# Three relational graph layers, attention mixing, feed-forward and top-two expert routing

A Trainium2 kernel in raw Bass, and a series of changes to it. Each change is traced through the code, then its result is given.

The kernel handles nodes in `NW` windows of `WIN` = 125, in four phases. Each of the first three phases transposes a window and multiplies it by all relation weights through `products`, and the result goes to a DRAM table. In each of the last three phases GPSIMD gathers table rows edge by edge, the vector engine builds one-hot matrices from `targets` and `nodes_now`, and `scatter` on the tensor engine uses them to sum the rows into `ps_out`. The last phase runs the experts of window `prev` (`up`, `Gelu`, `down`, `take`) while the window `cur` is scattered and normalised, with `router` giving the combine weights. Each engine has its own instruction stream, and counting semaphores such as `onehot_ready`, `act_done` and `rexp_ready` order them, instructions of one engine included.

## The inputs

The reference program's inputs, by name, type and shape:

~~~text
x: float32 [6250, 256]
src: int32 [206250]
dst: int32 [206250]
edge_type_8: int32 [206250]
L0_gnn_weights: float32 [3, 8, 256, 256]
L0_gnn_roots: float32 [3, 256, 256]
L0_gnn_biases: float32 [3, 256]
L0_mix_ln1_g: float32 [256]
L0_mix_ln1_b: float32 [256]
L0_mix_Wx: float32 [256, 256]
L0_mix_bx: float32 [256]
L0_mix_Wq: float32 [32, 4]
L0_mix_Wk: float32 [32, 4]
L0_mix_Wv: float32 [32, 32]
L0_mix_Wo: float32 [256, 256]
L0_mix_bo: float32 [256]
L0_mix_ln2_g: float32 [256]
L0_mix_ln2_b: float32 [256]
L0_mix_W1: float32 [256, 1024]
L0_mix_b1: float32 [1024]
L0_mix_W2: float32 [1024, 256]
L0_mix_b2: float32 [256]
L0_ffn_router_w: float32 [8, 256]
L0_ffn_w1: float32 [8, 256, 256]
L0_ffn_b1: float32 [8, 256]
L0_ffn_w2: float32 [8, 256, 256]
L0_ffn_b2: float32 [8, 256]
~~~

## The kernel

This version passes the check below. Parts that the changes do not touch are left out, as marked.

~~~python
import numpy as np
import concourse.bass as bass
from concourse import mybir
from concourse.alu_op_type import AluOpType as ALU
from contextlib import ExitStack
FP32 = mybir.dt.float32
I32 = mybir.dt.int32
U32 = mybir.dt.uint32
ACT = mybir.ActivationFunctionType
AX = mybir.AxisListType
EPS = 1e-5
WIN = 125
WIN_A = 112
TILE = 128
TILES = 2
RING = 14
UNIT = 2
GROUP_A = 7
def gps_program(nc, t):
    nodes, D = t["x"].shape
    edges = t["src"].shape[0]
    R = t["L0_gnn_weights"].shape[1]
    ROWS = R + 1
    K = D // 128
    NW = nodes // WIN
    assert nodes % WIN == 0 and NW % 2 == 0
    body_edges = TILE * TILES * RING
    BODIES = -(-edges // body_edges)
    CHUNKS = BODIES * RING
# ... lines 30 to 32 left out
    UNITS = CHUNKS // UNIT
    NT = CHUNKS * TILES
    TB = -(-NT // 128)
# ... lines 36 to 39 left out
    H, DH = 8, 32
    KR = t["L0_mix_Wq"].shape[1]
    HK = H * KR
    FF = t["L0_mix_W1"].shape[1]
    FJ = FF // 128
    E = t["L0_ffn_w1"].shape[0]
    PADDED = 1 << 20
    QK = 4 * KR
    BDW = 2 * QK + 128
    table = [nc.dram_tensor(f"table{l}", [nodes * ROWS, D], FP32).ap() for l in range(3)]
    table_nodes = [a.rearrange("(n r) d -> n (r d)", r=ROWS) for a in table]
    xn_dram = nc.dram_tensor("xn_scratch", [nodes, D], FP32).ap()
    res_dram = nc.dram_tensor("res_scratch", [nodes, D], FP32).ap()
    tile_ends_dram = nc.dram_tensor("tile_ends", [2, TB * 128], FP32).ap()
    with ExitStack() as ctx:
        ctx.enter_context(nc.allow_non_contiguous_dma(reason="a few vectors go to a feature a partition"))
        def sb(name, shape, dt=FP32):
            return ctx.enter_context(nc.sbuf_tensor(name, shape, dt))
        def sem(name):
            return ctx.enter_context(nc.semaphore(name))
        ident = sb("ident", [128, 128])
        iota_win = sb("iota_win", [128, WIN])
        win_base = sb("win_base", [128, NW])
        neg_half = sb("neg_half", [WIN, 1])
        zero_col = sb("zero_col", [128, 1])
        act_warm = sb("act_warm", [128, 1])
        ones_row = sb("ones_row", [HK, WIN])
        head_mask = sb("head_mask", [HK, D])
        iota_e = sb("iota_e", [WIN, E])
        gather_idx = sb("gather_idx", [128, TB * 128], I32)
        targets = sb("targets", [128, TB * 128])
        idx_now = sb("idx_now", [128, RING * TILES], U32)
# ... lines 72 to 74 left out
        W = sb("W", [128, K, ROWS * D])
# ... lines 76 to 102 left out
        VW = D + 1
# ... lines 104 to 121 left out
        fx = sb("fx", [WIN, D])
        r0 = [sb(f"r0_{i}", [WIN, D]) for i in range(2)]
        gT = sb("gT", [128, FJ, WIN])
        GB = FJ // K
        res_win = sb("res_win", [WIN, D])
        small = sb("small", [WIN, 16])
        newton = sb("newton", [WIN, 5])
        top8 = sb("top8", [WIN, 8])
        top8_idx = sb("top8_idx", [WIN, 8], U32)
        top_idx = sb("top_idx", [WIN, 2])
        probs = sb("probs", [WIN, E])
        pick = sb("pick", [WIN, 2, E])
        combine = sb("combine", [WIN, E])
        combT = sb("combT", [E, WIN])
        acc = [sb(f"acc{i}", [WIN, D]) for i in range(2)]
        NB_INTS = NW + 3
# ... lines 138 to 140 left out
        PREP = TB * 128
# ... lines 142 to 147 left out
        SP_ = max(n for n in range(1, 129) if edges % n == 0)
# ... lines 149 to 160 left out
        def ps(name, shape):
            return ctx.enter_context(nc.psum_tensor(name, shape, FP32))
# ... lines 163 to 246 left out
            def __init__(self, s, eng):
                self.s, self.eng, self.n = s, eng, 0
            def __call__(self, ins, base=0):
                self.n += 1
                ins.then_inc(self.s, 1)
                self.eng.wait_ge(self.s, base + self.n)
        EDGE_DMAS = (3 if full_blocks else 2) * 3 + 3
        N_MIX = 4 + 5 * K + FJ + 2 + 4 * 3 + 2 * E + 1
        def apart(eng):
            eng.sem_inc(waits_apart, 1)
        def stored_before(phase, turn):
            return turn * 32 + phase * 32 * (NW // 2)
        S_CHAIN, P2_CHAIN, P3_CHAIN, R_CHAIN = 4, 15, 13, 9
        block = ctx.enter_context(nc.Block())
        def read_int(eng, at, top):
            ap = bounds[0:1, bass.ds(at, 1)] if not isinstance(at, int) else bounds[0:1, at:at + 1]
            return eng.value_load(ap, min_val=0, max_val=top)
        LAST_TOP = (UNITS - 1) * NW
        def windows(eng, body, tail):
            body((0, 0, 0), None)
            with eng.Fori(0, NW // 2 - 1) as i:
                body((i * 2 + 1, 1, i), (i * 2, 0, i))
                body((i * 2 + 2, 0, i + 1), (i * 2 + 1, 1, i))
            last = (NW - 1, 1, NW // 2 - 1)
            body(last, (NW - 2, 0, NW // 2 - 1))
            tail(last)
        ORDER = (1, 0, 4, 2, 3)
        BANK = (0, 1, 2, 0, 1)
# ... lines 275 to 322 left out
        def _(pool):
# ... lines 324 to 360 left out
            for l in range(3):
                for i in range(2):
                    pool.wait_ge(table_stored[i], 32 * (NW // 2) * (l + 1))
                with pool.Fori(0, layer_turns) as i:
                    turn = pool.snap(layer_turns * l + i)
                    for s in range(RING):
                        if s in (0, GROUP_A):
                            pool.wait_ge(idx_loaded[int(s == GROUP_A)], turn * 16 + 16)
                        pool.wait_ge(slots_free, turn * RING + (s + 1))
                        apart(pool)
# ... lines 371 to 376 left out
        def _(act):
            def evac_y(phase, win, blocks):
                w, parity, turn = win
                T = w + phase * NW
                if 0 in blocks and not (phase == 0 and isinstance(w, int) and w < 2):
                    act.wait_ge(table_stored[parity], stored_before(phase, turn))
                for b in blocks:
                    act.wait_ge(y_done, T * 5 + (ORDER.index(b) + 1))
                    nc.scalar.copy(y_stage[parity][:, b * 2 * D:(b + 1) * 2 * D],
                                   ps_y[BANK[b]][0:WIN, 0:2 * D]).then_inc(y_evac_act, 1)
            def store_y(phase, win):
                w, parity, _ = win
                T = w + phase * NW
                act.wait_ge(y_evac_act, T * 3 + 3)
                act.wait_ge(y_evac_dve, T * 2 + 2)
                for p0, p1 in ((0, WIN_A), (WIN_A, WIN)):
                    act.dma_start(table_nodes[phase][bass.ds(w * WIN + p0, p1 - p0), :],
                                  y_stage[parity][p0:p1, :]).then_inc(table_stored[parity], 16)
            def copy_hT(phase, win):
                w, parity, _ = win
                act.wait_ge(tr_done, w + (phase * NW + 1))
                nc.scalar.copy(hT[parity][:, :, :], ps_tr[:, 0:K * WIN].rearrange("p (k n) -> p k n", k=K)
                               ).then_inc(hT_ready, 1)
            def rows(a, w):
                return a[bass.ds(w * WIN, WIN), :]
            def load_W(l):
                for k in range(K):
                    act.dma_start(W[:, k, 0:R * D].rearrange("p (r e) -> p r e", r=R),
                                  t["L0_gnn_weights"][l, :, k * 128:(k + 1) * 128, :]
                                  .rearrange("r p e -> p r e")).then_inc(W_loaded, 16)
                act.dma_start(W[:, :, R * D:ROWS * D],
                              t["L0_gnn_roots"][l].rearrange("(k p) e -> p k e", p=128)).then_inc(W_loaded, 16)
            act.dma_start(x_in[0][:, :], t["x"][0:WIN, :]).then_inc(x_loaded[0], 16)
            load_W(0)
            for l in range(3):
# ... lines 412 to 415 left out
            def mix(dst, src):
                nonlocal n_mix
                n_mix += 1
                act.dma_start(dst, src).then_inc(mix_loaded, 16)
# ... lines 420 to 439 left out
            def phase0(cur, prev):
                w, parity, turn = cur
                if not (isinstance(w, int) and w == NW - 1):
                    if prev:
                        act.wait_ge(xn_ready, w)
                    act.dma_start(x_in[1 - parity][:, :], rows(t["x"], w + 1)).then_inc(x_loaded[1 - parity], 16)
                act.wait_ge(xn_ready, w + 1)
                act.dma_start(rows(xn_dram, w), xn_in[parity][:, :]).then_inc(xn_stored[parity], 16)
                copy_hT(0, cur)
                if prev:
                    phase0_tail(prev)
            def phase0_tail(win):
                evac_y(0, win, (0, 2, 3))
                store_y(0, win)
# ... lines 454 to 460 left out
            def base_rows(l, w):
                return table_nodes[l][bass.ds(w * WIN, WIN), R * D:ROWS * D]
            def load_base(l, w, parity):
                act.dma_start(base_in[parity][:, :], base_rows(l, w)).then_inc(base_loaded[parity], 16)
            def phase1(cur, prev):
                w, parity, turn = cur
                load_base(0, w, parity)
                act.dma_start(xn_in[parity][:, :], rows(xn_dram, w)).then_inc(xn_loaded[parity], 16)
                act.wait_ge(xn_loaded[parity], turn * 16 + 16)
                nc.scalar.activation(xhat[:, :], xn_in[parity][:, :], ACT.Identity,
                                     scale=ln1_scale[:, bass.ds(w, 1)],
                                     bias=ln1_shift[:, bass.ds(w, 1)]).then_inc(xhat_ready, 1)
                act.wait_ge(out_done, w + 1)
                nc.scalar.activation(h_win[:, :], ps_out[0:WIN, 0:D], ACT.Relu).then_inc(h_ready, 1)
                act.wait_ge(mixT_done, w + 1)
                for k in range(K):
                    last = nc.scalar.activation(xhatT[:, k, :], ps_a[:, k * WIN:(k + 1) * WIN], ACT.Identity,
                                                scale=cols[:, 0, k:k + 1], bias=cols[:, 1, k:k + 1])
                last.then_inc(xhatT_ready, 1)
                if prev:
                    evac_y(1, prev, (0,))
                act.wait_ge(xm_done, w + 1)
                for k in range(K):
                    last = nc.scalar.activation(xmT[:, k, :], ps_b[:, k * WIN:(k + 1) * WIN], ACT.Identity,
                                                scale=1.0, bias=cols[:, 2, k:k + 1])
                last.then_inc(xmT_ready, 1)
                act.wait_ge(qkv_done, w + 1)
                nc.scalar.copy(v_all[:, bass.ds(w, 1), 0:D].rearrange("p w (c d) -> p (w c) d", c=K),
                               ps_c[0:WIN, 0:K * BDW].rearrange("p (c d) -> p c d", c=K)[:, :, 2 * QK:BDW]
                               ).then_inc(v_copied, 1)
                if prev:
                    evac_y(1, prev, (2, 3))
                    store_y(1, prev)
                copy_hT(1, cur)
            def phase1_tail(win):
                evac_y(1, win, (0, 2, 3))
                store_y(1, win)
# ... lines 498 to 500 left out
            act.wait_ge(mid_dve, 1)
            nc.scalar.activation(qk_all[:, :, 0:QK], qk_all[:, :, 0:QK], ACT.Exp).then_inc(mid_act, 1)
            act.wait_ge(mid_dve, 2)
            nc.scalar.activation(kexp[:, :, :], kexp[:, :, :], ACT.Exp).then_inc(mid_act, 1)
            act.wait_ge(y_done, 5 * 2 * NW)
            load_W(2)
# ... lines 507 to 510 left out
            def phase2(cur, prev):
# ... lines 512 to 514 left out
                load_base(1, w, parity)
                act.dma_start(xn_in[parity][:, :], rows(xn_dram, w)).then_inc(xn_loaded[parity], 16)
                act.dma_start(x_in[parity][:, :], rows(t["x"], w)).then_inc(x_loaded[parity], 16)
                act.wait_ge(out_done, w + (NW + 1))
                nc.scalar.activation(h_win[:, :], ps_out[0:WIN, 0:D], ACT.Relu).then_inc(h_ready, 1)
                act.wait_ge(qT_done, w + 1)
                nc.scalar.copy(qT[:, :], ps_a[0:HK, 0:WIN]).then_inc(qT_ready, 1)
                if prev:
                    gelus(prev)
# ... lines 524 to 534 left out
            def gelus(win):
                w = win[0]
                for j in range(FJ):
                    if j % 4 == 0:
                        act.wait_ge(ff_done, w * 2 + (j // 4 + 1))
                    bank = (ps_b, ps_c)[j // 4]
                    nc.scalar.activation(gT[:, j, :], bank[:, (j % 4) * WIN:(j % 4 + 1) * WIN], ACT.Gelu,
                                         bias=b1_col[:, j:j + 1]).then_inc(gelu_done, 1)
            def store_res(win):
                w = win[0]
                act.wait_ge(res_ready, w + 1)
                act.dma_start(rows(res_dram, w), res_win[:, :]).then_inc(res_stored, 16)
            def phase2_tail(win):
                gelus(win)
                evac_y(2, win, (0, 2, 3))
                store_y(2, win)
                store_res(win)
# ... lines 552 to 559 left out
            def phase3(cur, prev):
                w, parity, turn = cur
                load_base(2, w, parity)
                act.dma_start(xn_in[parity][:, :], rows(res_dram, w)).then_inc(xn_loaded[parity], 16)
                if prev:
                    copy_hT(3, prev)
                nc.scalar.activation(act_warm[:, :], zero_col[:, :], ACT.Exp)
                act.wait_ge(out_done, w + (2 * NW + 1))
                nc.scalar.activation(h_win[:, :], ps_out[0:WIN, 0:D], ACT.Tanh, scale=0.5).then_inc(tanh_ready, 1)
                if prev:
                    experts(prev)
            def experts(win):
                w, parity, _ = win
                act.wait_ge(lmax_ready, w + 1)
                nc.scalar.activation(probs[:, :], ps_a[0:WIN, 0:E], ACT.Exp, bias=small[:, 0:1],
                                     accum_out=small[:, 1:2]).then_inc(rexp_ready, 1)
                for e in range(E):
                    act.wait_ge(up_done, w * E + (e + 1))
                    if e >= GB:
                        act.wait_ge(down_done, w * E + (e - GB + 1))
                    for f in range(K):
                        last = nc.scalar.activation(gT[:, (e % GB) * K + f, :], ps_y[e % 3][:, f * WIN:(f + 1) * WIN],
                                                    ACT.Gelu, bias=b1e[:, e, f:f + 1])
                    last.then_inc(act_done, 1)
                    if e == 4:
                        act.wait_ge(combT_done, w + 1)
                        nc.scalar.copy(combT[:, :], ps_a[0:E, 256:256 + WIN]).then_inc(combT_ready, 1)
                act.wait_ge(acc_done, w * E + E)
                act.dma_start(rows(t["out"], w), acc[parity][:, :]).then_inc(out_stored[parity], 16)
            def phase3_tail(win):
                copy_hT(3, win)
                experts(win)
# ... lines 592 to 595 left out
        def _(dve):
            def evac_y(phase, win):
                w, parity, turn = win
                T = w + phase * NW
                if not (phase == 0 and isinstance(w, int) and w < 2):
                    dve.wait_ge(table_stored[parity], stored_before(phase, turn))
                dve.wait_ge(y_done, T * 5 + 1)
                nc.vector.tensor_copy(y_stage[parity][:, 2 * D:4 * D], ps_y[1][0:WIN, 0:2 * D]).then_inc(y_evac_dve, 1)
                dve.wait_ge(y_done, T * 5 + 3)
                nc.vector.tensor_tensor(y_stage[parity][:, R * D:ROWS * D], ps_y[1][0:WIN, 0:D],
                                        bias_bc[:, phase, :], ALU.add).then_inc(y_evac_dve, 1)
            def rsqrt(chain, done, var):
                v, bits, y, s = (newton[:, i:i + 1] for i in range(4))
                minus_half_v = newton[:, 4:5]
                nc.vector.tensor_scalar(minus_half_v, var, EPS, -0.5, ALU.add, ALU.mult)
                chain(nc.vector.tensor_scalar(v, var, EPS, None, ALU.add), done)
                chain(nc.vector.tensor_scalar(bits.bitcast(I32), v.bitcast(I32), 1, None,
                                              ALU.logical_shift_right), done)
                chain(nc.vector.tensor_scalar(y.bitcast(I32), bits.bitcast(I32), -1.0, float(0x5F3759DF),
                                              ALU.mult, ALU.add), done)
                for _ in range(3):
                    chain(nc.vector.scalar_tensor_tensor(out=s, in0=y, scalar=minus_half_v, in1=y,
                                                         op0=ALU.mult, op1=ALU.mult), done)
                    chain(nc.vector.scalar_tensor_tensor(out=y, in0=s, scalar=1.5, in1=y,
                                                         op0=ALU.add, op1=ALU.mult), done)
            once = Chain(prep_chain, dve)
            dve.wait_ge(edges_loaded, 16 * EDGE_DMAS)
            dve.wait_ge(consts_made, 5)
            nc.vector.scalar_tensor_tensor(out=prep_f, in0=prep_i, scalar=float(ROWS), in1=prep_t,
                                           op0=ALU.mult, op1=ALU.add)
            nc.vector.tensor_copy(prep_df, prep_d).then_inc(prep_ready, 1)
# ... lines 627 to 632 left out
            for i in range(2 * TB):
                b = i // 2
                dve.wait_ge(prep_tr, i + 1)
                dst = (gather_idx, targets)[i % 2]
                nc.vector.tensor_copy(dst[:, b * 128:(b + 1) * 128], ps_y[i % 2][:, 0:128]).then_inc(prep_ev, 1)
            dve.wait_ge(ends_loaded, 16)
            firsts = ends_bc[:, 0, :].rearrange("p (c j) -> p c j", j=TILES * UNIT)[:, :, 0]
# ... lines 640 to 659 left out
            def phase0(cur, prev):
# ... lines 661 to 668 left out
                chain(nc.vector.bn_aggr(mv[:, :], stats[:, :]), done)
                nc.vector.tensor_scalar(mv[:, 1:2], mv[:, 1:2], EPS, None, ALU.add).then_inc(var_ready, 1)
                dve.wait_ge(rstd_ready, w * 2 + 1)
                nc.vector.tensor_scalar(xn_in[parity][:, :], x_in[parity][:, :], mv[:, 0:1], rstd[:, :],
                                        ALU.subtract, ALU.mult).then_inc(xn_ready, 1)
                dve.wait_ge(xn_ready, w + 1)
                chain(nc.vector.bn_stats(stats[:, :], xn_in[parity][:, :]), done)
                apart(dve)
                chain(nc.vector.bn_aggr(mv[:, :], stats[:, :]), done)
                nc.vector.tensor_scalar(mv[:, 1:2], mv[:, 1:2], EPS, None, ALU.add).then_inc(var_ready, 1)
                dve.wait_ge(rstd_ready, w * 2 + 2)
                nc.vector.tensor_copy(ln1_scale[:, bass.ds(w, 1)], rstd[:, :])
                nc.vector.scalar_tensor_tensor(out=ln1_shift[:, bass.ds(w, 1)], in0=mv[:, 0:1], scalar=-1.0,
                                               in1=rstd[:, :], op0=ALU.mult, op1=ALU.mult).then_inc(ln1_ready, 1)
                assert chain.n == S_CHAIN
                if prev:
                    evac_y(0, prev)
            windows(dve, phase0, lambda win: evac_y(0, win))
            def onehot_unit(l, w, pos):
                n = dve.snap(((steps * l if l else 0) + pos + w) * UNIT)
                col = dve.snap((pos % UNITS) * (TILES * UNIT))
                for u in range(UNIT):
                    dve.wait_ge(onehot_used, n + (u + 1))
                    nc.vector.tensor_tensor(
                        onehot[u][:, :, :],
                        targets[:, bass.ds(col + u * TILES, TILES)].unsqueeze(2).broadcast_to([128, TILES, WIN]),
                        nodes_now[:, :].unsqueeze(1).broadcast_to([128, TILES, WIN]),
                        ALU.is_equal).then_inc(onehot_ready, 1)
            def first_onehots(l, w, first):
                if l or not (isinstance(w, int) and w == 0):
                    dve.wait_ge(onehot_ready, dve.snap(((steps * l if l else 0) + first + w) * UNIT))
                    apart(dve)
                nc.vector.tensor_scalar(nodes_now[:, :], iota_win[:, :], win_base[:, bass.ds(w, 1)], None,
                                        ALU.add).then_inc(nodes_set, 1)
                dve.wait_ge(nodes_set, w + (l * NW + 1))
                apart(dve)
                onehot_unit(l, w, first)
            steps = dve.snap(read_int(dve, NW - 1, LAST_TOP) + NW)
            def phase_windows(l, body, tail):
                first = dve.alloc_register(f"first_dve{l}")
                last = dve.alloc_register(f"last_dve{l}")
                dve.reg_mov(first, 0)
                dve.reg_mov(last, read_int(dve, 0, LAST_TOP))
                first_onehots(l, 0, 0)
                def bound(reg):
                    return dve.snap(reg, min_val=0, max_val=LAST_TOP)
                def whole(cur, prev):
                    w = cur[0]
                    with dve.Fori(bound(first) + 1, bound(last) + 1) as pos:
                        onehot_unit(l, w, pos)
                    def ahead():
                        if isinstance(w, int) and w == NW - 1:
                            return
                        following = read_int(dve, w + 1, LAST_TOP)
                        dve.reg_mov(first, last)
                        dve.reg_mov(last, following)
                        first_onehots(l, w + 1, bound(first))
                    body(cur, prev, ahead)
                windows(dve, whole, tail)
            def phase1(cur, prev, ahead):
                w = cur[0]
                if prev:
                    evac_y(1, prev)
                dve.wait_ge(qkv_done, w + 1)
                dve.wait_ge(v_copied, w + 1)
                nc.vector.tensor_copy(qk_all[:, bass.ds(w * K, K), :],
                                      ps_c[0:WIN, 0:K * BDW].rearrange("p (c d) -> p c d", c=K)[:, :, 0:2 * QK]
                                      ).then_inc(qk_copied, 1)
                ahead()
# ... lines 738 to 749 left out
            once(nc.vector.tensor_reduce(kmax[:, :], ps_a[0:HK, 0:WIN], axis=AX.X, op=ALU.max))
            nc.vector.tensor_scalar(kdiag[:, :], ident[0:HK, 0:HK], kmax[:, :], None, ALU.mult).then_inc(mid_ops, 1)
            dve.wait_ge(mid_pe, 2)
            kb = ps_b[0:WIN, 0:HK].rearrange("p (c j) -> p c j", c=K)
# ... lines 754 to 762 left out
            nc.vector.tensor_tensor(q4, q4, qk_sum[:, :, :].unsqueeze(3).broadcast_to([WIN, NW * K, 4, KR]),
                                    ALU.mult).then_inc(mid_dve, 1)
            dve.wait_ge(mid_pe, 3)
            once(nc.vector.reciprocal(kv_recip[:, :], ps_c[0:HK, D:VW]))
            once(nc.vector.tensor_scalar(kv_scaled[:, :], ps_c[0:HK, 0:D], kv_recip[:, :], None, ALU.mult))
            nc.vector.tensor_tensor(kv[:, :], kv_scaled[:, :], head_mask[:, :], ALU.mult).then_inc(mid_ops, 1)
            dve.wait_ge(mid_pe, 4)
            nc.vector.tensor_copy(kvT[:, :, :], ps_a[:, 0:K * HK].rearrange("p (k j) -> p k j", k=K)).then_inc(mid_ops, 1)
            dve.wait_ge(mid_pe, 5)
            nc.vector.tensor_copy(kvWo[:, :], ps_b[0:HK, 0:D]).then_inc(mid_ops, 1)
            def phase2(cur, prev, ahead):
# ... lines 774 to 781 left out
                chain(nc.vector.bn_stats(stats[:, :], fx[:, :]), done)
                apart(dve)
                chain(nc.vector.bn_aggr(mv[:, :], stats[:, :]), done)
                rsqrt(chain, done, mv[:, 1:2])
                nc.vector.tensor_scalar(xhat[:, :], fx[:, :], mv[:, 0:1], newton[:, 2:3],
                                        ALU.subtract, ALU.mult).then_inc(xhat_ready, 1)
                chain(nc.vector.scalar_tensor_tensor(out=r0[parity][:, :], in0=fx[:, :], scalar=0.5,
                                                     in1=x_in[parity][:, :], op0=ALU.add, op1=ALU.add), done)
                chain(nc.vector.tensor_tensor(r0[parity][:, :], r0[parity][:, :], mix_bc[:, 1, :], ALU.add), done)
                assert chain.n == P2_CHAIN, chain.n
                ahead()
                if prev:
                    phase2_tail(prev)
            def phase2_tail(win):
                w, parity, _ = win
                if not (isinstance(w, int) and w == 0):
                    dve.wait_ge(res_stored, w * 16)
                dve.wait_ge(ffo_done, w + 1)
                nc.vector.tensor_tensor(res_win[:, :], ps_tr[0:WIN, 0:D], r0[parity][:, :], ALU.add).then_inc(res_ready, 1)
                evac_y(2, win)
            phase_windows(1, phase2, phase2_tail)
            def layer_out(cur):
                w, parity, turn = cur
                done = w * P3_CHAIN + NW * (S_CHAIN + P2_CHAIN)
                chain = Chain(dve_chain, dve)
                dve.wait_ge(tanh_ready, w + 1)
                dve.wait_ge(xn_loaded[parity], turn * 16 + (16 + 2 * 16 * (NW // 2)))
                chain(nc.vector.scalar_tensor_tensor(out=fx[:, :], in0=h_win[:, :], scalar=0.5,
                                                     in1=xn_in[parity][:, :], op0=ALU.mult, op1=ALU.add), done)
                chain(nc.vector.bn_stats(stats[:, :], fx[:, :]), done)
                apart(dve)
                chain(nc.vector.bn_aggr(mv[:, :], stats[:, :]), done)
                rsqrt(chain, done, mv[:, 1:2])
                nc.vector.tensor_scalar(xhat[:, :], fx[:, :], mv[:, 0:1], newton[:, 2:3],
                                        ALU.subtract, ALU.mult).then_inc(t_ready, 1)
                dve.wait_ge(t_ready, w + 1)
                if not (isinstance(w, int) and w < 2):
                    dve.wait_ge(out_stored[parity], turn * 16)
                chain(nc.vector.tensor_tensor(acc[parity][:, :], fx[:, :], xhat[:, :], ALU.add), done)
                return chain.n
            def router(win, meanwhile=None):
                w = win[0]
                chain = Chain(router_chain, dve)
                done = w * R_CHAIN
                dve.wait_ge(logits_done, w + 1)
                nc.vector.tensor_reduce(small[:, 0:1], ps_a[0:WIN, 0:E], axis=AX.X, op=ALU.max,
                                        negate=True).then_inc(lmax_ready, 1)
                if meanwhile:
                    meanwhile()
                dve.wait_ge(rexp_ready, w + 1)
                chain(nc.vector.reciprocal(small[:, 4:5], small[:, 1:2]), done)
                chain(nc.vector.tensor_scalar(probs[:, :], probs[:, :], small[:, 4:5], None, ALU.mult), done)
                apart(dve)
                chain(nc.vector.max(out=top8[:, :], in_=probs[:, :]), done)
                apart(dve)
                chain(nc.vector.max_index(out=top8_idx[:, :], in_max=top8[:, :], in_values=probs[:, :]), done)
                chain(nc.vector.tensor_copy(top_idx[:, :], top8_idx[:, 0:2]), done)
                chain(nc.vector.tensor_scalar(small[:, 5:6], top8[:, 0:1], top8[:, 1:2], 1e-12, ALU.add, ALU.max), done)
                chain(nc.vector.reciprocal(small[:, 6:7], small[:, 5:6]), done)
                chain(nc.vector.tensor_scalar(small[:, 8:10], top8[:, 0:2], small[:, 6:7], None, ALU.mult), done)
                for i in range(2):
                    last = nc.vector.tensor_scalar(pick[:, i, :], iota_e[:, :], top_idx[:, i:i + 1],
                                                   small[:, 8 + i:9 + i], ALU.is_equal, ALU.mult)
                chain(last, done)
                nc.vector.tensor_tensor(combine[:, :], pick[:, 0, :], pick[:, 1, :], ALU.add).then_inc(comb_ready, 1)
                dve.wait_ge(comb_ready, w + 1)
                assert chain.n == R_CHAIN, chain.n
            def take(win, experts):
                w, parity, turn = win
                for e in experts:
                    if e % 2 == 0:
                        dve.wait_ge(down_done, w * E + (e + 2))
                    nc.vector.scalar_tensor_tensor(
                        out=acc[parity][:, :], in0=(ps_b, ps_c)[e // 2 % 2][0:WIN, e % 2 * D:(e % 2 + 1) * D],
                        scalar=combine[:, e:e + 1], in1=acc[parity][:, :],
                        op0=ALU.mult, op1=ALU.add).then_inc(acc_done, 1)
                    dve.wait_ge(acc_done, w * E + (e + 1))
            def take_b2(win):
                w, parity, _ = win
                dve.wait_ge(b2_done, w + 1)
                nc.vector.tensor_tensor(acc[parity][:, :], acc[parity][:, :], ps_a[0:WIN, 0:D],
                                        ALU.add).then_inc(b2_taken, 1)
                dve.wait_ge(b2_taken, w + 1)
            def phase3(cur, prev, ahead):
                if prev:
                    router(prev, ahead)
                    take(prev, range(0, 2))
                else:
                    ahead()
                assert layer_out(cur) == P3_CHAIN
                if prev:
                    take(prev, range(2, E // 2))
                    take_b2(prev)
                    take(prev, range(E // 2, E))
            def phase3_tail(win):
                router(win)
                take(win, range(0, E // 2))
                take_b2(win)
                take(win, range(E // 2, E))
            phase_windows(2, phase3, phase3_tail)
        @block.tensor
        def _(pe):
# ... lines 884 to 887 left out
            for i in range(2 * TB):
# ... lines 889 to 891 left out
                src = (prep_f, prep_df)[i % 2]
                nc.tensor.transpose(ps_y[i % 2][:, 0:128], src[:, b * 128:(b + 1) * 128], ident[:, :]).then_inc(prep_tr, 1)
            pe.wait_ge(prep_chain, 5)
            nc.tensor.matmul(ps_a[0:1, 0:NW], bounds_f[:, 0:1], ident[0:NW, 0:NW], start=True, stop=True)
            nc.tensor.matmul(ps_a[0:1, NW:NW + 1], order_cnt[:, 0:1], ones_col[:, :], start=True, stop=True).then_inc(bounds_tr, 1)
            def transform(phase, win, src):
                T = win[0] + phase * NW
                if not (isinstance(T, int) and T == 0):
                    pe.wait_ge(hT_ready, T)
                for k in range(K):
                    last = nc.tensor.transpose(ps_tr[:, k * WIN:(k + 1) * WIN], src[:, k * 128:(k + 1) * 128],
                                               ident[0:WIN, 0:WIN])
                last.then_inc(tr_done, 1)
            def products(phase, win, blocks=ORDER):
                w, parity, _ = win
                T = w + phase * NW
# ... lines 908 to 925 left out
            def phase0(cur, prev):
                w, parity, _ = cur
                pe.wait_ge(xn_ready, w + 1)
                transform(0, cur, xn_in[parity])
                if prev:
                    products(0, prev)
# ... lines 932 to 934 left out
            extra = pe.snap(read_int(pe, NW + 1, NW))
            def scatter(l, cur, first, last):
                w, parity, turn = cur
                free = {0: (h_ready, 0), 1: (h_ready, NW), 2: (tanh_ready, 0)}[l]
                if not (isinstance(w, int) and w == 0):
                    pe.wait_ge(free[0], w + free[1])
                elif l:
                    pe.wait_ge(h_ready, l * NW)
                def unit(pos, start):
                    n = pe.snap(((steps * l if l else 0) + pos + w) * UNIT)
                    for u in range(UNIT):
                        ch = pos * UNIT + u
                        pe.wait_ge(chunks_ready, ch + (layer_positions * l + 1) if l else ch + 1)
                        slot = pe.snap((ch % RING) * (TILES * D))
                        pe.wait_ge(onehot_ready, n + (u + 1))
                        for j in range(TILES):
                            mm = nc.tensor.matmul(ps_out[0:WIN, 0:D], onehot[u][:, j, :],
# ... lines 952 to 956 left out
                with pe.If(last > first):
                    with pe.Fori(first + 1, last + 1) as pos:
                        n = unit(pos, False)
                        pe.wait_ge(onehot_used, n + UNIT)
                        pe.sem_inc(slots_free, UNIT)
                pe.wait_ge(base_loaded[parity], turn * 16 + (16 + l * 16 * (NW // 2)))
                nc.tensor.matmul(ps_out[0:WIN, 0:D], ident[0:WIN, 0:WIN], base_in[parity][:, :],
                                 start=False, stop=True).then_inc(out_done, 1)
            def phase_windows(l, before, body, tail):
                first = pe.alloc_register(f"first_pe{l}")
                pe.reg_mov(first, 0)
                def whole(cur, prev):
                    before(prev)
                    last = read_int(pe, cur[0], LAST_TOP)
                    scatter(l, cur, pe.snap(first, min_val=0, max_val=LAST_TOP), last)
                    pe.reg_mov(first, last)
                    body(cur, prev)
                windows(pe, whole, tail)
                pe.wait_ge(onehot_used, steps * ((l + 1) * UNIT) + UNIT)
                apart(pe)
                with pe.Fori(0, extra) as _:
                    pe.sem_inc(slots_free, UNIT)
            pe.wait_ge(mix_loaded, 16 * N_MIX)
            pe.wait_ge(W_loaded, 16 * (K + 1) * 2)
            def phase1(cur, prev):
                w = cur[0]
                pe.wait_ge(xhat_ready, w + 1)
                for k in range(K):
                    last = nc.tensor.transpose(ps_a[:, k * WIN:(k + 1) * WIN], xhat[:, k * 128:(k + 1) * 128],
                                               ident[0:WIN, 0:WIN])
                last.then_inc(mixT_done, 1)
                if prev:
                    products(1, prev, (1, 0))
                pe.wait_ge(xhatT_ready, w + 1)
                for m in range(K):
                    for k in range(K):
                        last = nc.tensor.matmul(ps_b[:, m * WIN:(m + 1) * WIN], Wx[:, k, m * 128:(m + 1) * 128],
                                                xhatT[:, k, :], start=(k == 0), stop=(k == K - 1))
                last.then_inc(xm_done, 1)
                if prev:
                    products(1, prev, (4,))
                pe.wait_ge(xmT_ready, w + 1)
                if prev:
                    pe.wait_ge(qk_copied, w)
                for c in range(K):
                    last = nc.tensor.matmul(ps_c[0:WIN, c * BDW:(c + 1) * BDW], xmT[:, c, :], Wqkv[:, :],
                                            start=True, stop=True)
                last.then_inc(qkv_done, 1)
                if prev:
                    products(1, prev, (2, 3))
                pe.wait_ge(h_ready, w + 1)
                transform(1, cur, h_win)
            phase_windows(0, lambda prev: None, phase1, lambda win: products(1, win))
            pe.wait_ge(mid_ops, 1)
            nc.tensor.transpose(ps_a[0:HK, 0:WIN], kmax_part[:, :], ident[0:WIN, 0:WIN]).then_inc(mid_pe, 1)
            pe.wait_ge(mid_ops, 2)
            nc.tensor.matmul(ps_b[0:WIN, 0:HK], ones_row[:, :], kdiag[:, :], start=True, stop=True).then_inc(mid_pe, 1)
            pe.wait_ge(mid_act, 2)
            for w in range(NW):
# ... lines 1016 to 1038 left out
            def down_projection(win):
                w = win[0]
                pe.wait_ge(hT_ready, w + (2 * NW + 1))
                for j in range(FJ):
                    pe.wait_ge(gelu_done, w * FJ + (j + 1))
                    last = nc.tensor.matmul(ps_tr[0:WIN, 0:D], gT[:, j, :], W2[:, j, :],
                                            start=(j == 0), stop=(j == FJ - 1))
                last.then_inc(ffo_done, 1)
            def phase2(cur, prev):
                w = cur[0]
                pe.wait_ge(q_ready, w + 1)
                nc.tensor.transpose(ps_a[0:HK, 0:WIN], q_cur[:, :], ident[0:WIN, 0:WIN]).then_inc(qT_done, 1)
                if prev:
                    up_projection(prev)
                pe.wait_ge(qT_ready, w + 1)
                nc.tensor.matmul(ps_a[0:WIN, 0:D], qT[:, :], kvWo[:, :], start=True, stop=True).then_inc(attn_done, 1)
                if prev:
                    down_projection(prev)
# ... lines 1057 to 1068 left out
            def phase2_tail(win):
                up_projection(win)
                down_projection(win)
                products(2, win)
# ... lines 1073 to 1077 left out
            def tokens_transposed(win):
                pe.wait_ge(t_ready, win[0] + 1)
                transform(3, win, xhat)
            def experts(win):
                w, parity, _ = win
                pe.wait_ge(hT_ready, w + (3 * NW + 1))
                for k in range(K):
                    last = nc.tensor.matmul(ps_a[0:WIN, 0:E], hT[parity][:, k, :], rwT[:, k, :],
                                            start=(k == 0), stop=(k == K - 1))
                last.then_inc(logits_done, 1)
                def up(e):
                    if e >= 3:
                        pe.wait_ge(act_done, w * E + (e - 2))
                    for f in range(K):
                        for k in range(K):
                            last = nc.tensor.matmul(ps_y[e % 3][:, f * WIN:(f + 1) * WIN],
                                                    w1e[:, e, k, f * 128:(f + 1) * 128], hT[parity][:, k, :],
                                                    start=(k == 0), stop=(k == K - 1))
                    last.then_inc(up_done, 1)
                def down(e):
                    pe.wait_ge(act_done, w * E + (e + 1))
                    if e >= 4 and e % 2 == 0:
                        pe.wait_ge(acc_done, w * E + (e - 2))
                    for f in range(K):
                        last = nc.tensor.matmul((ps_b, ps_c)[e // 2 % 2][0:WIN, e % 2 * D:(e % 2 + 1) * D],
                                                gT[:, (e % GB) * K + f, :],
                                                w2e[:, e, f, :], start=(f == 0), stop=(f == K - 1))
                    last.then_inc(down_done, 1)
                up(0)
                up(1)
                up(2)
                for e in range(3, E + 3):
                    down(e - 3)
                    if e < E:
                        up(e)
                    if e == 5:
                        pe.wait_ge(comb_ready, w + 1)
                        nc.tensor.transpose(ps_a[0:E, 256:256 + WIN], combine[:, :],
                                            ident[0:WIN, 0:WIN]).then_inc(combT_done, 1)
                    if e == 6:
                        pe.wait_ge(combT_ready, w + 1)
                        nc.tensor.matmul(ps_a[0:WIN, 0:D], combT[:, :], b2e[:, :], start=True,
                                         stop=True).then_inc(b2_done, 1)
            def phase3_before(prev):
                if prev:
                    tokens_transposed(prev)
            def phase3_tail(win):
                tokens_transposed(win)
                experts(win)
            phase_windows(2, phase3_before, lambda cur, prev: experts(prev) if prev else None, phase3_tail)
_OUT = "out_0_dram"
def kernel(**inputs):
# ... lines 1130 to 1133 left out
    for name, value in inputs.items():
        a = np.ascontiguousarray(value)
        arrays[f"in_{name}_dram"] = a
        t[name] = nc.dram_tensor(f"in_{name}_dram", a.shape, mybir.dt.from_np(a.dtype), kind="ExternalInput").ap()
    t["out"] = nc.dram_tensor(_OUT, arrays["in_x_dram"].shape, FP32, kind="ExternalOutput").ap()
# ... lines 1139 to 1142 left out
~~~

## The check

Each version is built for the chip and then run in the instruction-level simulator with its race detector on. The run must end, and the outputs must be finite and agree with the reference within bounds. A version can fail by a data race (a PSUM bank conflict among them), a semaphore race, a deadlock, NaN or inf, wrong values, a read of memory that it has not written, or a refusal by the build. The simulator fills memory that was never written with NaN and refuses most reads of bytes that still belong to an earlier tile.

## Change 1, to the kernel above

~~~diff
--- before.py
+++ after.py
@@ -62,7 +62,6 @@
         win_base = sb("win_base", [128, NW])
         neg_half = sb("neg_half", [WIN, 1])
         zero_col = sb("zero_col", [128, 1])
-        act_warm = sb("act_warm", [128, 1])
         ones_row = sb("ones_row", [HK, WIN])
         head_mask = sb("head_mask", [HK, D])
         iota_e = sb("iota_e", [WIN, E])
@@ -125,7 +124,7 @@
         GB = FJ // K
         res_win = sb("res_win", [WIN, D])
         small = sb("small", [WIN, 16])
-        newton = sb("newton", [WIN, 5])
+        newton = sb("newton", [WIN, 4])
         top8 = sb("top8", [WIN, 8])
         top8_idx = sb("top8_idx", [WIN, 8], U32)
         top_idx = sb("top_idx", [WIN, 2])
@@ -256,7 +255,7 @@
             eng.sem_inc(waits_apart, 1)
         def stored_before(phase, turn):
             return turn * 32 + phase * 32 * (NW // 2)
-        S_CHAIN, P2_CHAIN, P3_CHAIN, R_CHAIN = 4, 15, 13, 9
+        S_CHAIN, P2_CHAIN, P3_CHAIN, R_CHAIN = 4, 18, 17, 9
         block = ctx.enter_context(nc.Block())
         def read_int(eng, at, top):
             ap = bounds[0:1, bass.ds(at, 1)] if not isinstance(at, int) else bounds[0:1, at:at + 1]
@@ -563,16 +562,12 @@
                 act.dma_start(xn_in[parity][:, :], rows(res_dram, w)).then_inc(xn_loaded[parity], 16)
                 if prev:
                     copy_hT(3, prev)
-                nc.scalar.activation(act_warm[:, :], zero_col[:, :], ACT.Exp)
                 act.wait_ge(out_done, w + (2 * NW + 1))
                 nc.scalar.activation(h_win[:, :], ps_out[0:WIN, 0:D], ACT.Tanh, scale=0.5).then_inc(tanh_ready, 1)
                 if prev:
                     experts(prev)
             def experts(win):
                 w, parity, _ = win
-                act.wait_ge(lmax_ready, w + 1)
-                nc.scalar.activation(probs[:, :], ps_a[0:WIN, 0:E], ACT.Exp, bias=small[:, 0:1],
-                                     accum_out=small[:, 1:2]).then_inc(rexp_ready, 1)
                 for e in range(E):
                     act.wait_ge(up_done, w * E + (e + 1))
                     if e >= GB:
@@ -581,6 +576,10 @@
                         last = nc.scalar.activation(gT[:, (e % GB) * K + f, :], ps_y[e % 3][:, f * WIN:(f + 1) * WIN],
                                                     ACT.Gelu, bias=b1e[:, e, f:f + 1])
                     last.then_inc(act_done, 1)
+                    if e == 1:
+                        act.wait_ge(lmax_ready, w + 1)
+                        nc.scalar.activation(probs[:, :], ps_a[0:WIN, 0:E], ACT.Exp, bias=small[:, 0:1],
+                                             accum_out=small[:, 1:2]).then_inc(rexp_ready, 1)
                     if e == 4:
                         act.wait_ge(combT_done, w + 1)
                         nc.scalar.copy(combT[:, :], ps_a[0:E, 256:256 + WIN]).then_inc(combT_ready, 1)
@@ -606,18 +605,16 @@
                                         bias_bc[:, phase, :], ALU.add).then_inc(y_evac_dve, 1)
             def rsqrt(chain, done, var):
                 v, bits, y, s = (newton[:, i:i + 1] for i in range(4))
-                minus_half_v = newton[:, 4:5]
-                nc.vector.tensor_scalar(minus_half_v, var, EPS, -0.5, ALU.add, ALU.mult)
                 chain(nc.vector.tensor_scalar(v, var, EPS, None, ALU.add), done)
                 chain(nc.vector.tensor_scalar(bits.bitcast(I32), v.bitcast(I32), 1, None,
                                               ALU.logical_shift_right), done)
                 chain(nc.vector.tensor_scalar(y.bitcast(I32), bits.bitcast(I32), -1.0, float(0x5F3759DF),
                                               ALU.mult, ALU.add), done)
                 for _ in range(3):
-                    chain(nc.vector.scalar_tensor_tensor(out=s, in0=y, scalar=minus_half_v, in1=y,
+                    chain(nc.vector.scalar_tensor_tensor(out=s, in0=y, scalar=v, in1=y,
                                                          op0=ALU.mult, op1=ALU.mult), done)
-                    chain(nc.vector.scalar_tensor_tensor(out=y, in0=s, scalar=1.5, in1=y,
-                                                         op0=ALU.add, op1=ALU.mult), done)
+                    chain(nc.vector.tensor_scalar(s, s, -0.5, 1.5, ALU.mult, ALU.add), done)
+                    chain(nc.vector.tensor_tensor(y, y, s, ALU.mult), done)
             once = Chain(prep_chain, dve)
             dve.wait_ge(edges_loaded, 16 * EDGE_DMAS)
             dve.wait_ge(consts_made, 5)
@@ -785,8 +782,7 @@
                 rsqrt(chain, done, mv[:, 1:2])
                 nc.vector.tensor_scalar(xhat[:, :], fx[:, :], mv[:, 0:1], newton[:, 2:3],
                                         ALU.subtract, ALU.mult).then_inc(xhat_ready, 1)
-                chain(nc.vector.scalar_tensor_tensor(out=r0[parity][:, :], in0=fx[:, :], scalar=0.5,
-                                                     in1=x_in[parity][:, :], op0=ALU.add, op1=ALU.add), done)
+                chain(nc.vector.tensor_tensor(r0[parity][:, :], fx[:, :], x_in[parity][:, :], ALU.add), done)
                 chain(nc.vector.tensor_tensor(r0[parity][:, :], r0[parity][:, :], mix_bc[:, 1, :], ALU.add), done)
                 assert chain.n == P2_CHAIN, chain.n
                 ahead()
@@ -805,9 +801,9 @@
                 done = w * P3_CHAIN + NW * (S_CHAIN + P2_CHAIN)
                 chain = Chain(dve_chain, dve)
                 dve.wait_ge(tanh_ready, w + 1)
+                chain(nc.vector.tensor_scalar(r0[0][:, :], h_win[:, :], 0.5, 0.5, ALU.mult, ALU.add), done)
                 dve.wait_ge(xn_loaded[parity], turn * 16 + (16 + 2 * 16 * (NW // 2)))
-                chain(nc.vector.scalar_tensor_tensor(out=fx[:, :], in0=h_win[:, :], scalar=0.5,
-                                                     in1=xn_in[parity][:, :], op0=ALU.mult, op1=ALU.add), done)
+                chain(nc.vector.tensor_tensor(fx[:, :], r0[0][:, :], xn_in[parity][:, :], ALU.add), done)
                 chain(nc.vector.bn_stats(stats[:, :], fx[:, :]), done)
                 apart(dve)
                 chain(nc.vector.bn_aggr(mv[:, :], stats[:, :]), done)
~~~

The change drops `act_warm` and `minus_half_v`, moves the router `Exp` after the `Gelu` of expert 1, lengthens `rsqrt`, and adds the 0.5 in `layer_out` through `r0[0]` instead of in `phase2`. Two things are to be checked: whether `P2_CHAIN` and `P3_CHAIN` equal the chained instructions on which `done` relies, and whether 0.5 enters `fx` in `layer_out` exactly once, with `r0[0]` free when written.

`layer_out` chains the `r0[0]` write, the `fx` sum, `bn_stats`, `bn_aggr`, `rsqrt` and the `acc` sum. The new `rsqrt` chains three instructions and then three rounds of three, 12 in place of 9. That makes 5 + 12 = 17, the new `P3_CHAIN`. In `phase2` one chained `r0` line replaces another, so only `rsqrt` moves that count, from 15 to 18. Both asserts compare `chain` counts with these constants, and `done` in `layer_out` is built from the same names.

`phase2` now puts `fx + x_in` into `r0` without 0.5, and that sum travels through `res_win` and `res_dram` to `xn_in`. `layer_out` forms 0.5 times tanh plus 0.5 in `r0[0]` and adds `xn_in`, so 0.5 enters once.

The last earlier reader of `r0[0]` is `phase2_tail` of window `NW - 2`, which posts `res_ready`. `store_res` waits for that post, and `phase2_tail` of window `NW - 1` waits for `res_stored` at `(NW - 1) * 16`. Afterwards each `r0[0]` write and its `fx` read are chained, so the buffer is free at every write.

The moved `Exp` closes no circle. `logits_done` and `up(0)` to `up(2)` need no `act_done`, and `comb_ready`, awaited at `e == 5`, stands behind `act_done` of expert 2, whose `Gelu` follows the `Exp`. The logits in `ps_a` are overwritten no earlier than that wait on `comb_ready`, which `router` posts after `rexp_ready`.

Verdict: it passes the check.

Result: the version passed the check.

## Change 2, on top of change 1

~~~diff
--- before.py
+++ after.py
@@ -568,6 +568,9 @@
                     experts(prev)
             def experts(win):
                 w, parity, _ = win
+                act.wait_ge(lmax_ready, w + 1)
+                nc.scalar.activation(probs[:, :], ps_a[0:WIN, 0:E], ACT.Exp, bias=small[:, 0:1],
+                                     accum_out=small[:, 1:2]).then_inc(rexp_ready, 1)
                 for e in range(E):
                     act.wait_ge(up_done, w * E + (e + 1))
                     if e >= GB:
@@ -576,10 +579,6 @@
                         last = nc.scalar.activation(gT[:, (e % GB) * K + f, :], ps_y[e % 3][:, f * WIN:(f + 1) * WIN],
                                                     ACT.Gelu, bias=b1e[:, e, f:f + 1])
                     last.then_inc(act_done, 1)
-                    if e == 1:
-                        act.wait_ge(lmax_ready, w + 1)
-                        nc.scalar.activation(probs[:, :], ps_a[0:WIN, 0:E], ACT.Exp, bias=small[:, 0:1],
-                                             accum_out=small[:, 1:2]).then_inc(rexp_ready, 1)
                     if e == 4:
                         act.wait_ge(combT_done, w + 1)
                         nc.scalar.copy(combT[:, :], ps_a[0:E, 256:256 + WIN]).then_inc(combT_ready, 1)
@@ -703,24 +702,16 @@
             steps = dve.snap(read_int(dve, NW - 1, LAST_TOP) + NW)
             def phase_windows(l, body, tail):
                 first = dve.alloc_register(f"first_dve{l}")
-                last = dve.alloc_register(f"last_dve{l}")
                 dve.reg_mov(first, 0)
-                dve.reg_mov(last, read_int(dve, 0, LAST_TOP))
                 first_onehots(l, 0, 0)
-                def bound(reg):
-                    return dve.snap(reg, min_val=0, max_val=LAST_TOP)
                 def whole(cur, prev):
                     w = cur[0]
-                    with dve.Fori(bound(first) + 1, bound(last) + 1) as pos:
+                    last = read_int(dve, w, LAST_TOP)
+                    with dve.Fori(dve.snap(first, min_val=0, max_val=LAST_TOP) + 1, last + 1) as pos:
                         onehot_unit(l, w, pos)
-                    def ahead():
-                        if isinstance(w, int) and w == NW - 1:
-                            return
-                        following = read_int(dve, w + 1, LAST_TOP)
-                        dve.reg_mov(first, last)
-                        dve.reg_mov(last, following)
-                        first_onehots(l, w + 1, bound(first))
-                    body(cur, prev, ahead)
+                    dve.reg_mov(first, last)
+                    more = not (isinstance(w, int) and w == NW - 1)
+                    body(cur, prev, (lambda: first_onehots(l, w + 1, last)) if more else (lambda: None))
                 windows(dve, whole, tail)
             def phase1(cur, prev, ahead):
                 w = cur[0]
~~~

The change moves the router `Exp` back before the expert loop and has the vector engine's `phase_windows` load `last` per window, copying it into `first` before `body` runs. Two things are to be checked: whether `last` still holds window `w`'s bound when the lambda calls `first_onehots`, and whether the wait on `lmax_ready` can be met before any `Gelu` of that window has run.

`last = read_int(dve, w, LAST_TOP)` is one `value_load` per call of `whole`. `dve.reg_mov(first, last)` writes `first` and only reads `last`. The `Fori` takes its lower bound from `dve.snap(first, ...)` before that move, so it covers the previous bound + 1 up to `last`. The lambda runs inside `body` of the same call, ahead of the next window's load, so `last` is window `w`'s bound. Its wait asks `onehot_ready` for `(steps * l + last + w + 1) * UNIT`. Windows 0 to `w` make `last + w + 1` units in the layer, so every reader of `nodes_now` has finished before the rewrite.

On the tensor engine `experts` begins with `hT_ready`, posted by `copy_hT(3, prev)` ahead of `experts(prev)` on the scalar engine. The `rwT` matmuls then post `logits_done` before `up(0)`. `router` waits for `logits_done`, reduces, and posts `lmax_ready` before it calls `meanwhile()` or waits for `rexp_ready`. No `act_done` stands on that path, so the `Exp` can run before any `Gelu` of the window, and the loop after it proceeds.

Verdict: it passes the check.

Result: the version passed the check.

## Change 3, on top of change 2

~~~diff
--- before.py
+++ after.py
@@ -568,9 +568,6 @@
                     experts(prev)
             def experts(win):
                 w, parity, _ = win
-                act.wait_ge(lmax_ready, w + 1)
-                nc.scalar.activation(probs[:, :], ps_a[0:WIN, 0:E], ACT.Exp, bias=small[:, 0:1],
-                                     accum_out=small[:, 1:2]).then_inc(rexp_ready, 1)
                 for e in range(E):
                     act.wait_ge(up_done, w * E + (e + 1))
                     if e >= GB:
@@ -579,6 +576,10 @@
                         last = nc.scalar.activation(gT[:, (e % GB) * K + f, :], ps_y[e % 3][:, f * WIN:(f + 1) * WIN],
                                                     ACT.Gelu, bias=b1e[:, e, f:f + 1])
                     last.then_inc(act_done, 1)
+                    if e == 1:
+                        act.wait_ge(lmax_ready, w + 1)
+                        nc.scalar.activation(probs[:, :], ps_a[0:WIN, 0:E], ACT.Exp, bias=small[:, 0:1],
+                                             accum_out=small[:, 1:2]).then_inc(rexp_ready, 1)
                     if e == 4:
                         act.wait_ge(combT_done, w + 1)
                         nc.scalar.copy(combT[:, :], ps_a[0:E, 256:256 + WIN]).then_inc(combT_ready, 1)
@@ -691,9 +692,6 @@
                         nodes_now[:, :].unsqueeze(1).broadcast_to([128, TILES, WIN]),
                         ALU.is_equal).then_inc(onehot_ready, 1)
             def first_onehots(l, w, first):
-                if l or not (isinstance(w, int) and w == 0):
-                    dve.wait_ge(onehot_ready, dve.snap(((steps * l if l else 0) + first + w) * UNIT))
-                    apart(dve)
                 nc.vector.tensor_scalar(nodes_now[:, :], iota_win[:, :], win_base[:, bass.ds(w, 1)], None,
                                         ALU.add).then_inc(nodes_set, 1)
                 dve.wait_ge(nodes_set, w + (l * NW + 1))
~~~

The change moves the router `Exp` after the `Gelu` of expert 1 and removes from `first_onehots` the wait on `onehot_ready` with its `apart` call. Two things are to be checked: whether the waits around `rexp_ready` and `comb_ready` can all be met in the new order, and whether the previous window's reads of `nodes_now` are ordered before `first_onehots` rewrites it.

`logits_done`, `up(0)`, `up(1)` and `up(2)` need no `act_done`, and `router` posts `lmax_ready` before it waits for `rexp_ready`. The `Exp` after expert 1 can therefore run. `comb_ready` is awaited at `e == 5`, behind `act_done` of expert 2, whose `Gelu` follows the `Exp`. These waits can all be met.

`onehot_unit` issues `UNIT` = 2 `is_equal` instructions per unit, and each reads `nodes_now`. Their waits on `onehot_used` stand before those reads, so they cannot cover them. With the wait on `onehot_ready` gone, each caller must supply the order. `phase1` waits for `qkv_done`, which follows `scatter`, and `phase2` runs chained waits first. In `phase3` a window with a predecessor waits for `logits_done`, behind `scatter` too.

Window 0 of `phase3` has no predecessor and goes straight to `else: ahead()`. After the last `is_equal` of its `Fori`, the next vector instruction is the `tensor_scalar` that writes `nodes_now` for window 1. No wait lies between that write and the last unit's reads, so the write races with them. Issue order on the vector queue is no completion.

Verdict: it fails with a data race.

Result: the version failed with a data race.

~~~text
RaceCondition: Single-core race (core 0)
WRITE(nodes_now) without proper synchronization with prior op READ(nodes_now) which is DVE instruction #3801, but this WRITE is only synchronized with DVE instructions through #3799.
Prior Instruction I-3111 : DVE TensorTensor out=[dt.float32@onehot1_set:[[250, 128], [1, 250]]] in=[dt.float32@targets_set:R[DVE_tmp_3116][[1664, 128], [1, 2], [0, 125]], dt.float32@nodes_now_set:[[125, 128], [0, 2], [1, 125]]] op=AluOpType.is_equal  update:S[onehot_ready]++1
[cut]
~~~

## Change 4, to the kernel above

~~~diff
--- before.py
+++ after.py
@@ -706,24 +706,16 @@
             steps = dve.snap(read_int(dve, NW - 1, LAST_TOP) + NW)
             def phase_windows(l, body, tail):
                 first = dve.alloc_register(f"first_dve{l}")
-                last = dve.alloc_register(f"last_dve{l}")
                 dve.reg_mov(first, 0)
-                dve.reg_mov(last, read_int(dve, 0, LAST_TOP))
                 first_onehots(l, 0, 0)
-                def bound(reg):
-                    return dve.snap(reg, min_val=0, max_val=LAST_TOP)
                 def whole(cur, prev):
                     w = cur[0]
-                    with dve.Fori(bound(first) + 1, bound(last) + 1) as pos:
+                    last = read_int(dve, w, LAST_TOP)
+                    with dve.Fori(dve.snap(first, min_val=0, max_val=LAST_TOP) + 1, last + 1) as pos:
                         onehot_unit(l, w, pos)
-                    def ahead():
-                        if isinstance(w, int) and w == NW - 1:
-                            return
-                        following = read_int(dve, w + 1, LAST_TOP)
-                        dve.reg_mov(first, last)
-                        dve.reg_mov(last, following)
-                        first_onehots(l, w + 1, bound(first))
-                    body(cur, prev, ahead)
+                    dve.reg_mov(first, last)
+                    more = not (isinstance(w, int) and w == NW - 1)
+                    body(cur, prev, (lambda: first_onehots(l, w + 1, last)) if more else (lambda: None))
                 windows(dve, whole, tail)
             def phase1(cur, prev, ahead):
                 w = cur[0]
~~~

The change removes the vector engine's `last` register in `phase_windows`, loads the bound at each window's start, and copies it into `first` before `body` runs. Two things are to be checked: whether `first` holds the previous window's bound at each `Fori` over `pos`, including across loop iterations, and whether `last` still holds window `w`'s bound when the lambda calls `first_onehots`.

`dve.reg_mov(first, 0)` precedes window 0, whose `Fori` then runs from 1 through `last`. After the `Fori`, `dve.reg_mov(first, last)` stores that window's bound, and the next call of `whole` takes `dve.snap(first, ...)` before moving again. `windows` calls the body for `i * 2 + 1` and `i * 2 + 2` inside its loop, so each iteration executes both snaps and both moves. At the start of iteration `i` the register holds the bound of window `i * 2`, and at the last window that of `NW - 2`. Each layer has its own `first_dve{l}`.

`last` is one `value_load` per call of `whole`, and the move only reads it. The lambda runs inside `body` of the same call, before another window's load. `first_onehots(l, w + 1, last)` thus begins at the position where window `w` ended, as on the tensor engine after `pe.reg_mov(first, last)`. Its wait is for `(steps * l + last + w + 1) * UNIT` one-hots. Windows 0 to `w` make `last + w + 1` units, so all readers of `nodes_now` are finished and the count can be reached.

Verdict: it passes the check.

Result: the version passed the check.
